# Windowed attention, mLSTM, then two layers of causal attention and gated FFN

A Trainium2 kernel in raw Bass, and a series of changes to it. Each change is traced through the code, then its result is given.

The kernel keeps 4096 tokens of width 128 on chip and runs them through phases: `load_phase`, `window_attention`, `mlstm`, and `causal_attention` and `gated_ffn` for each layer. In every phase after `load_phase` each engine that takes part runs its own `step(i, ...)` under `sweep`, a software pipeline in which `live(i, lag, N)` selects the group or tile `i - lag` that a stage works on. Groups hold four 128-token tiles, so there are 8 groups, while `causal_attention` goes through 32 single tiles. Data passes between engines through SBUF and PSUM tensors, and within a phase order between engines comes from semaphores: `.then_inc` on the producing instruction and a counted `wait_ge` on the consumer's queue. Some buffers have two slots chosen by parity, and the others are guarded by waits on the reader's count before they are rewritten.

## The inputs

The reference program's inputs, by name, type and shape:

~~~text
x: float32 [64, 64, 128]
ctx_1024: float32 [64, 64, 128]
L0_attn_Wq: float32 [128, 128]
L0_attn_bq: float32 [128]
L0_attn_Wk: float32 [128, 128]
L0_attn_bk: float32 [128]
L0_attn_Wv: float32 [128, 128]
L0_attn_bv: float32 [128]
L0_attn_Wo: float32 [128, 128]
L0_attn_bo: float32 [128]
L0_xattn_igate_kernel: float32 [384, 4]
L0_xattn_igate_bias: float32 [4]
L0_xattn_fgate_kernel: float32 [384, 4]
L0_xattn_fgate_bias: float32 [4]
L0_xattn_rms_scale: float32 [32]
L0_ffn_wqkv: float32 [2, 128, 1536]
L0_ffn_q_scale: float32 [2, 64]
L0_ffn_k_scale: float32 [2, 64]
L0_ffn_wo: float32 [2, 512, 128]
L0_ffn_ln_g: float32 [2, 128]
L0_ffn_ln_b: float32 [2, 128]
L0_ffn_w1: float32 [2, 128, 682]
L0_ffn_b1: float32 [2, 682]
L0_ffn_w2: float32 [2, 341, 128]
L0_ffn_b2: float32 [2, 128]
~~~

## The kernel

This version passes the check below. Parts that the changes do not touch are left out, as marked.

~~~python
from contextlib import ExitStack
import numpy as np
import concourse.bass as bass
from concourse import mybir
F32 = mybir.dt.float32
F32R = mybir.dt.float32r
BF16 = mybir.dt.bfloat16
ALU = mybir.AluOpType
ACT = mybir.ActivationFunctionType
X_AXIS = mybir.AxisListType.X
P = 128
NSEQ, SEQ, D = 64, 64, 128
TOKENS = NSEQ * SEQ
TILES = TOKENS // P
GT = 4
GROUPS = TILES // GT
GN = GT * P
GS = GN // SEQ
AH, AHD, WIN = 16, 8, 5
HALF = WIN // 2
PADSEQ = SEQ + 2 * HALF
MH, MHD = 4, 32
LH, LHD = 8, 64
INNER = LH * LHD
HID = 341
HCH = (128, 128, 85)
DEPTH = 2
NEG = -1e30
LN_EPS = 1e-5
CONSTS = {}
_at = 0
for _name, _n in (("ident", 128), ("headsum", AH), ("winmask", WIN * AH), ("causal", SEQ), ("keyquery", SEQ),
                  ("tri", 128), ("negfold", SEQ), ("sameseq", 128), ("shift", 128), ("rot", 4 * LHD), ("eps", 4),
                  ("seqstart", 128)):
    CONSTS[_name] = (_at, _at + _n)
    _at += _n
NCONST = _at
def ahead(n):
    return not isinstance(n, int) or n > 0
def wait(eng, sem, n):
    if ahead(n):
        eng.wait_ge(sem, n)
def live(i, lag, n):
    return not isinstance(i, int) or 0 <= i - lag < n
def sweep(eng, n, lag, unroll, step):
    first = -(-(lag) // unroll) * unroll
    for i in range(first):
        step(i, i % unroll)
    with eng.Fori(first // unroll, n // unroll) as u:
        for k in range(unroll):
            step(u * unroll + k if unroll > 1 else u, k)
    for i in range(n, n + lag):
        step(i, i % unroll)
def group_rows(x, g):
    return x[:, bass.ds(g * GT, GT), :]
class Semaphores:
    def __init__(self, nc):
        self.nc, self.all = nc, []
    def __call__(self, name):
        self.all.append(self.nc.alloc_semaphore(name))
        return self.all[-1]
    def clear(self):
        self.nc.clear_and_free_semaphores(self.all)
        self.nc.all_engine_barrier()
def apart(eng, sem):
    eng.sem_inc(sem, 1)
class Norm:
    def __init__(self, sb, sem, tag):
        self.stats = sb(f"{tag}_stats", [P, GT, 12])
        self.meanvar = sb(f"{tag}_meanvar", [P, GT, 2])
        self.logvar = sb(f"{tag}_logvar", [P, GT])
        self.rstd = sb(f"{tag}_rstd", [P, GT])
        self.s_stats = sem(f"{tag}_stats_done")
        self.s_meanvar = sem(f"{tag}_meanvar_done")
        self.s_logvar = sem(f"{tag}_logvar_done")
        self.s_rstd = sem(f"{tag}_rstd_done")
        self.s_apart = sem(f"{tag}_apart")
def norm_stats(dve, nm, x, g):
    for j in range(GT):
        dve.bn_stats(nm.stats[:, j, 0:6], x[:, g * GT + j, :]).then_inc(nm.s_stats, 1)
    dve.wait_ge(nm.s_stats, (g + 1) * GT)
    apart(dve, nm.s_apart)
    for j in range(GT):
        dve.bn_aggr(nm.meanvar[:, j, :], nm.stats[:, j, 0:6]).then_inc(nm.s_meanvar, 1)
def norm_rstd(act, nm, eps, g):
    act.wait_ge(nm.s_meanvar, (g + 1) * GT)
    act.activation(nm.logvar[:, :], nm.meanvar[:, :, 1], ACT.Ln, bias=eps).then_inc(nm.s_logvar, 1)
    act.wait_ge(nm.s_logvar, g + 1)
    act.activation(nm.rstd[:, :], nm.logvar[:, :], ACT.Exp, scale=-0.5).then_inc(nm.s_rstd, 1)
def norm_apply(dve, nm, out, x, g, s_out):
    dve.wait_ge(nm.s_rstd, g + 1)
    for j in range(GT):
        dve.tensor_scalar(out(j), x[:, g * GT + j, :], nm.meanvar[:, j, 0:1], nm.rstd[:, j:j + 1],
                          ALU.subtract, ALU.mult).then_inc(s_out, 1)
def load_phase(nc, t, dram):
    with ExitStack() as ctx:
        sem = Semaphores(nc)
        ctx.callback(sem.clear)
        s_const, s_x, s_zero, s_cast = sem("const_loaded"), sem("x_loaded"), sem("pads_zeroed"), sem("masks_cast")
        s_w, s_kv, s_tab = sem("weights_loaded"), sem("kv_gates_summed"), sem("ctx_ones_set")
        block = ctx.enter_context(nc.Block())
        @block.sync
        def _(sp):
            sp.dma_start(t["const"][:], dram["const"]).then_inc(s_const, 16)
            for g in range(GROUPS):
                src = dram["x"].rearrange("(t p) f -> p t f", p=P)[:, g * GT:(g + 1) * GT, :]
                sp.dma_start(t["X"][:, g * GT:(g + 1) * GT, :], src).then_inc(s_x, 16)
            sp.wait_ge(s_x, 16 * GROUPS)
        @block.scalar
        def _(act):
            n = 0
            for name in ("wq", "wk", "wv", "wo", "abias", "bo", "gate_q", "gate_k", "gate_v", "gate_bias",
                         "rms", "winspread"):
                act.dma_start(t[name][:], dram[name]).then_inc(s_w, 16)
                n += 16
            act.wait_ge(s_w, n)
            n = 0
            for name in ("wqkv", "lwo", "qks", "w1", "w2", "ffncols", "b2"):
                for layer in range(DEPTH):
                    act.dma_start(t[name][layer][:], dram[f"{name}{layer}"]).then_inc(t["s_layers"], 16)
                    n += 16
            t["layers_loaded"] = n
        @block.gpsimd
        def _(pool):
            pool.memset(t["kpad"][:], 0.0).then_inc(s_zero, 1)
            pool.memset(t["vpad"][:], 0.0).then_inc(s_zero, 1)
            pool.memset(t["ctxpad"][:], 1.0).then_inc(s_zero, 1)
            pool.memset(t["qdiag"][:], 0.0).then_inc(s_zero, 1)
        @block.vector
        def _(dve):
            c = t["c"]
            dve.wait_ge(s_const, 16)
            dve.tensor_copy(t["ident16"][:], c("ident")).then_inc(s_cast, 1)
            dve.tensor_copy(t["causal16"][:],
                            c("causal").unsqueeze(1).broadcast_to([P, 8, SEQ])).then_inc(s_cast, 1)
            dve.tensor_copy(t["keyquery16"][:],
                            c("keyquery").unsqueeze(1).broadcast_to([P, 8, SEQ])).then_inc(s_cast, 1)
            dve.wait_ge(s_w, 16 * 12)
            dve.tensor_tensor(t["gate_kv"][:], t["gate_k"][:], t["gate_v"][:], ALU.add).then_inc(s_kv, 1)
            dve.tensor_scalar(t["rms1"][:], t["rms"][:], 1.0, None, ALU.add).then_inc(s_kv, 1)
def window_attention(nc, t):
    with ExitStack() as ctx:
        def sb(name, shape, dt=F32):
            return ctx.enter_context(nc.sbuf_tensor(name, shape, dt))
        def ps(name, shape):
            return ctx.enter_context(nc.psum_tensor(name, shape, F32))
        sem = Semaphores(nc)
        ctx.callback(sem.clear)
        X, c = t["X"], t["c"]
        kpad, vpad = t["kpad"], t["vpad"]
        nm = Norm(sb, sem, "an")
        h = sb("a_h", [P, GT, D])
        hT = sb("a_hT", [P, GN])
        q = sb("a_q", [P, GS, SEQ])
# ... lines 155 to 174 left out
        s_exp, s_sum, s_inv, s_pn = sem("a_exp_done"), sem("a_sum_done"), sem("a_inverse_done"), sem("a_probs_ready")
        s_pturned, s_pT = sem("a_probs_turned"), sem("a_pT_ready")
        s_spread, s_pv, s_acc = sem("a_probs_spread"), sem("a_pv_ready"), sem("a_sum_of_pv")
        s_out, s_res, s_bias = sem("a_out_done"), sem("a_residual_done"), sem("a_bias_added")
        eps = c("eps")[:, 0:1]
        maskb = c("winmask").unsqueeze(1).broadcast_to([P, GT, WIN * AH])
        N = GROUPS
        LAG = 3
        block = ctx.enter_context(nc.Block())
        @block.tensor
        def _(pe):
            def step(i, _):
# ... lines 187 to 205 left out
                if live(i, 1, N):
                    g = i - 1
                    pe.wait_ge(s_h, GT * (g + 1))
                    wait(pe, s_pT, g - 1)
                    for j in range(GT):
                        mm = pe.transpose(ps_turn[:, j * P:(j + 1) * P], h[:, j, :], c("ident"))
# ... lines 212 to 216 left out
                if live(i, 2, N):
# ... lines 218 to 224 left out
                    mm.then_inc(s_pturned, 1)
                    pe.wait_ge(s_pT, g + 1)
                    for w in range(WIN):
                        wait(pe, s_pv, WIN * g + w - 1)
# ... lines 229 to 232 left out
        def _(act):
            act.preload_act_table_set("natural_log_exp_and_others")
            def step(i, _):
                if live(i, 2, N):
                    g = i - 2
                    act.wait_ge(s_sub, g + 1)
                    act.activation(prob[:], score[:], ACT.Exp, scale=float(AHD) ** -0.5).then_inc(s_exp, 1)
                if live(i, 1, N):
                    g = i - 1
                    act.wait_ge(s_turned, g + 1)
                    act.activation(hT[:], ps_turn[:], ACT.Copy).then_inc(s_hT, 1)
                    act.wait_ge(s_qkv, 3 * g + 1)
                    wait(act, s_prod_d, 3 * g)
                    wait(act, s_prod_p, 2 * g)
                    act.activation(q[:], ps_qkv[:, 0, :].rearrange("p (s t) -> p s t", t=SEQ), ACT.Identity,
                                   bias=t["abias"][:, 0:1]).then_inc(s_q, 1)
                    act.wait_ge(s_qkv, 3 * g + 2)
                    act.activation(kpad[:, :, HALF:HALF + SEQ],
                                   ps_qkv[:, 1, :].rearrange("p (s t) -> p s t", t=SEQ), ACT.Identity,
                                   bias=t["abias"][:, 1:2]).then_inc(s_k, 1)
                    act.wait_ge(s_qkv, 3 * g + 3)
                    act.activation(vpad[:, bass.ds(g * GS, GS), HALF:HALF + SEQ],
                                   ps_qkv[:, 2, :].rearrange("p (s t) -> p s t", t=SEQ), ACT.Identity,
                                   bias=t["abias"][:, 2:3]).then_inc(s_v, 1)
                if live(i, 2, N):
                    g = i - 2
                    act.wait_ge(s_pturned, g + 1)
                    act.activation(pT[:], ps_turn[0:WIN * AH, :], ACT.Copy).then_inc(s_pT, 1)
                if live(i, 0, N):
                    norm_rstd(act, nm, eps, i)
            sweep(act, N, LAG, 1, step)
        def window_product(eng, w, s):
            eng.tensor_tensor(prod[:, w, :].rearrange("p (s t) -> p s t", t=SEQ), q[:], kpad[:, :, w:w + SEQ],
                              ALU.mult).then_inc(s, 1)
        @block.vector
        def _(dve):
            def step(i, _):
                if live(i, 2, N):
# ... lines 271 to 277 left out
                    dve.tensor_reduce(smax[:], score[:].rearrange("p j w h -> p j h w"), X_AXIS,
                                      ALU.max).then_inc(s_max, 1)
                    dve.wait_ge(s_max, g + 1)
                    dve.tensor_tensor(score[:], score[:], smax[:].unsqueeze(2).broadcast_to([P, GT, WIN, AH]),
# ... lines 282 to 321 left out
        def _(pool):
            def step(i, _):
                if live(i, 1, N):
                    g = i - 1
                    pool.wait_ge(s_q, g + 1)
                    pool.wait_ge(s_k, g + 1)
                    wait(pool, s_sc, g)
                    for w in range(3, WIN):
                        window_product(pool, w, s_prod_p)
                    pool.wait_ge(s_h, GT * (g + 1))
                    pool.tensor_tensor(group_rows(X, g), group_rows(X, g),
                                       t["bo"][:].unsqueeze(1).broadcast_to([P, GT, D]), ALU.add).then_inc(s_bias, 1)
                if live(i, 2, N):
                    g = i - 2
                    wait(pool, s_out, g)
                    sums = [acc[:, 0, :], acc[:, 1, :], acc[:, 2, :], attnT[:, :]]
                    for w in range(1, WIN):
                        pool.wait_ge(s_pv, WIN * g + w + 1)
                        if w > 1:
                            pool.wait_ge(s_acc, 4 * g + w - 1)
                        pool.tensor_tensor(sums[w - 1], pv[:, 0, :] if w == 1 else sums[w - 2], pv[:, w, :],
                                           ALU.add).then_inc(s_acc, 1)
            sweep(pool, N, LAG, 1, step)
def mlstm(nc, t, dram):
    with ExitStack() as ctx:
        def sb(name, shape, dt=F32):
            return ctx.enter_context(nc.sbuf_tensor(name, shape, dt))
        def ps(name, shape):
            return ctx.enter_context(nc.psum_tensor(name, shape, F32))
        sem = Semaphores(nc)
        ctx.callback(sem.clear)
        X, Y, c = t["X"], t["Y"], t["c"]
        ctxpad, qdiag = t["ctxpad"], t["qdiag"]
        GH = GT * MH
        nm, ny = Norm(sb, sem, "bn"), Norm(sb, sem, "yn")
        h = sb("b_h", [P, GT, D])
        ctx_in = sb("b_ctx", [P, 2, GT, D])
# ... lines 359 to 380 left out
        G0, C0, U0, M0 = 0, 64, 128, 256
        s_ctx, s_pad = [sem("b_ctx_loaded0"), sem("b_ctx_loaded1")], sem("b_ctxpad_ready")
        s_h, s_turned, s_qT, s_cT, s_qdiag = (sem(f"b_{n}") for n in
                                              ("h_ready", "turned", "qT_ready", "cT_ready", "qdiag_ready"))
        s_gate, s_gsb, s_fabs, s_fexp, s_fln, s_logf = (sem(f"b_{n}") for n in
                                                        ("gates_done", "gates_ready", "fabs", "fexp", "fln", "logf"))
        s_cs, s_u, s_csum, s_uT, s_scan, s_mT, s_umax, s_negm, s_floor = (
            sem(f"b_{n}") for n in ("cs_done", "u_ready", "csum_ready", "uT_done", "scan_done", "umax_turned",
                                    "umax_ready", "negm_ready", "floor_ready"))
        s_spread, s_mbc, s_dlog, s_decay, s_st, s_weight, s_av = (
            sem(f"b_{n}") for n in ("spread_ready", "decay_log_done", "decay_log_ready", "decay_ready",
                                    "scores_done", "weights_ready", "output_done"))
        s_norm, s_neps, s_inv, s_ho, s_hsq, s_ms, s_lms, s_rms, s_hn, s_hr, s_x, s_y = (
            sem(f"b_{n}") for n in ("norm", "norm_eps", "inverse", "ho", "ho_squared", "meansquare", "log_ms",
                                    "rms", "hn_ready", "hr_ready", "x_updated", "y_ready"))
        s_apart, s_apart_pool = sem("b_apart"), sem("b_apart_pool")
        N, LAG = GROUPS, 3
        block = ctx.enter_context(nc.Block())
        @block.sync
        def _(sp):
            def step(i, par):
                if live(i, 0, N):
                    wait(sp, s_turned, i - 1)
                    wait(sp, s_pad, i - 1)
                    sp.dma_start(ctx_in[:, par, :, :], dram["ctx"].rearrange("(t p) f -> p t f", p=P)[
                        :, bass.ds(i * GT, GT), :]).then_inc(s_ctx[par], 16)
            sweep(sp, N, LAG, 2, step)
        def ctx_count(g, par):
            return 16 * (g // 2 + 1) if isinstance(g, int) else (g - par + 2) * 8
        @block.tensor
        def _(pe):
            def step(i, par):
# ... lines 413 to 422 left out
                if live(i, 1, N):
                    g = i - 1
                    pe.wait_ge(s_h, GT * (g + 1))
                    pe.wait_ge(s_ctx[1 - par], ctx_count(g, 1 - par))
                    wait(pe, s_qdiag, 4 * g)
                    wait(pe, s_cT, g)
# ... lines 429 to 433 left out
                if live(i, 2, N):
                    g = i - 2
                    wait(pe, s_weight, 2 * g)
                    for j in range(GT):
                        for s in range(2):
# ... lines 439 to 455 left out
                def output(tiles):
                    for j in tiles:
                        for hd in range(MH):
                            for s in range(2):
                                at = (j % 2) * MH * (MHD + 1) + hd * (MHD + 1)
                                mm = pe.matmul(ps_decay[s * SEQ:(s + 1) * SEQ, j // 2, at:at + MHD + 1],
                                               weight[s * SEQ:(s + 1) * SEQ, j * MH + hd, :],
                                               ctxpad[s * SEQ:(s + 1) * SEQ, par, j, hd, :], start=True, stop=True)
                    mm.then_inc(s_av, 1)
                if live(i, 2, N):
                    g = i - 2
                    pe.wait_ge(s_weight, 2 * (g + 1))
                    pe.wait_ge(s_pad, g + 1)
                    apart(pe, s_apart)
                    output((0, 1))
                if live(i, 1, N):
                    g = i - 1
                    pe.wait_ge(s_logf, g + 1)
                    pe.matmul(ps_small[:, C0:C0 + GH], c("tri"), logf[:], start=True, stop=True).then_inc(s_cs, 1)
                if live(i, 2, N):
                    output((2, 3))
                if live(i, 1, N):
                    g = i - 1
                    pe.wait_ge(s_u, g + 1)
                    pe.wait_ge(s_csum, g + 1)
                    pe.transpose(ps_small[0:GH, U0:U0 + P], u[:, 1 - par, :], c("ident")).then_inc(s_uT, 1)
                    pe.wait_ge(s_scan, g + 1)
                    apart(pe, s_apart)
                    pe.transpose(ps_small[:, M0:M0 + GH], umaxT[:], c("ident")[0:GH, 0:GH]).then_inc(s_mT, 1)
            sweep(pe, N, LAG, 2, step)
        @block.scalar
        def _(act):
            act.preload_act_table_set("natural_log_exp_and_others")
            eps, one = c("eps")[:, 0:1], c("eps")[:, 2:3]
            small_eps = c("eps")[:, 1:2]
            def step(i, par):
                if live(i, 2, N):
                    g = i - 2
                    act.wait_ge(s_dlog, 2 * (g + 1))
                    wait(act, s_weight, 2 * g)
                    act.activation(decay[:], decay_log[:], ACT.Exp).then_inc(s_decay, 1)
                if live(i, 1, N):
                    g = i - 1
                    act.wait_ge(s_turned, g + 1)
                    wait(act, s_gate, g)
                    act.activation(qT[:], ps_turn[:, 0, :], ACT.Copy).then_inc(s_qT, 1)
                    wait(act, s_st, 2 * (g - 1))
                    act.activation(cT[:, 1 - par, :], ps_turn[:, 1, :], ACT.Copy).then_inc(s_cT, 1)
                    for hd in range(MH):
                        rows = slice(hd * MHD, (hd + 1) * MHD)
                        act.activation(qdiag[rows, 1 - par, :, hd, :],
                                       ps_turn[rows, 0, :].rearrange("p (s t) -> p s t", t=SEQ),
                                       ACT.Copy).then_inc(s_qdiag, 1)
                    act.wait_ge(s_gsb, g + 1)
                    wait(act, s_logf, g)
                    act.activation(fabs[:], gate[:, :, MH:2 * MH], ACT.Abs).then_inc(s_fabs, 1)
                    act.wait_ge(s_fabs, g + 1)
                    act.activation(fexp[:], fabs[:], ACT.Exp, scale=-1.0).then_inc(s_fexp, 1)
                    act.wait_ge(s_fexp, g + 1)
                    act.activation(fln[:], fexp[:], ACT.Ln, bias=one).then_inc(s_fln, 1)
                if live(i, 0, N):
                    norm_rstd(act, nm, eps, i)
                if live(i, 2, N):
                    g = i - 2
                    act.wait_ge(s_ho, g + 1)
                    wait(act, s_ms, g)
                    act.activation(hsq[:], ho[:], ACT.Square).then_inc(s_hsq, 1)
                    act.wait_ge(s_ms, g + 1)
                    act.activation(lms[:], ms[:], ACT.Ln, bias=small_eps, scale=1.0 / MHD).then_inc(s_lms, 1)
                    act.wait_ge(s_lms, g + 1)
                    wait(act, s_hn, g)
                    act.activation(rms[:], lms[:], ACT.Exp, scale=-0.5).then_inc(s_rms, 1)
                if live(i, 1, N):
                    g = i - 1
                    act.wait_ge(s_negm, g + 1)
                    wait(act, s_norm, g - 1)
                    act.activation(floor[:, 1 - par, :], negm[:], ACT.Exp).then_inc(s_floor, 1)
                if live(i, 3, N):
                    norm_rstd(act, ny, eps, i - 3)
            sweep(act, N, LAG, 2, step)
        @block.vector
        def _(dve):
            def step(i, par):
                if live(i, 2, N):
# ... lines 540 to 550 left out
                if live(i, 2, N):
# ... lines 552 to 554 left out
                    for b in range(2):
                        dve.wait_ge(s_st, 2 * g + b + 1)
                        dve.scalar_tensor_tensor(out=weight[:, b * 8:(b + 1) * 8, :].rearrange("p x t -> p (x t)"),
                                                 in0=ps_score[:, b, :], scalar=float(MHD) ** -0.5,
                                                 in1=decay[:, b * 8:(b + 1) * 8, :].rearrange("p x t -> p (x t)"),
                                                 op0=ALU.mult, op1=ALU.mult).then_inc(s_weight, 1)
                if live(i, 1, N):
                    g = i - 1
# ... lines 563 to 581 left out
                    dve.tensor_tensor_scan(umaxT[:], c("seqstart")[0:GH, :], ps_small[0:GH, U0:U0 + P], 0.0,
                                           ALU.add, ALU.max).then_inc(s_scan, 1)
                    dve.wait_ge(s_mT, g + 1)
                    wait(dve, s_spread, g)
# ... lines 586 to 590 left out
                if live(i, 2, N):
# ... lines 592 to 595 left out
                    dve.tensor_tensor(norm[:].rearrange("p (b x) -> p b x", b=2), out[:, :, :, MHD],
                                      floor[:, par, :].rearrange("p (b x) -> p b x", b=2), ALU.max).then_inc(s_norm, 1)
                    dve.wait_ge(s_norm, g + 1)
                    dve.tensor_scalar(norm_eps[:], norm[:], 1e-6, None, ALU.add).then_inc(s_neps, 1)
# ... lines 600 to 629 left out
            sweep(dve, N, LAG, 2, step)
        @block.gpsimd
        def _(pool):
            def step(i, par):
                if live(i, 1, N):
                    g = i - 1
                    pool.wait_ge(s_ctx[1 - par], ctx_count(g, 1 - par))
                    wait(pool, s_av, 2 * (g - 1))
                    apart(pool, s_apart_pool)
                    pool.tensor_scalar(ctxpad[:, 1 - par, :, :, 0:MHD],
                                       ctx_in[:, 1 - par, :, :].rearrange("p j (h d) -> p j h d", d=MHD),
                                       1.0, None, ALU.mult).then_inc(s_pad, 1)
                    pool.wait_ge(s_umax, g + 1)
                    wait(pool, s_mbc, g)
                    pool.tensor_tensor(spread[:], c("negfold").unsqueeze(1).broadcast_to([P, GH, SEQ]),
                                       umax[:].unsqueeze(2).broadcast_to([P, GH, SEQ]), ALU.mult).then_inc(s_spread, 1)
                if live(i, 2, N):
                    g = i - 2
                    pool.wait_ge(s_hn, g + 1)
                    wait(pool, s_x, g)
                    pool.tensor_tensor(hr[:], hn[:], t["rms1"][:].unsqueeze(1).broadcast_to([P, GH, MHD]),
                                       ALU.mult).then_inc(s_hr, 1)
                    pool.wait_ge(s_hr, g + 1)
                    pool.tensor_tensor(group_rows(X, g), group_rows(X, g),
                                       hr[:].rearrange("p (j h) d -> p j (h d)", j=GT), ALU.add).then_inc(s_x, 1)
            sweep(pool, N, LAG, 2, step)
def causal_attention(nc, t, layer):
    with ExitStack() as ctx:
        def sb(name, shape, dt=F32):
            return ctx.enter_context(nc.sbuf_tensor(f"c{layer}_{name}", shape, dt))
        def ps(name, shape):
            return ctx.enter_context(nc.psum_tensor(f"c{layer}_{name}", shape, F32))
        phase_sems = Semaphores(nc)
        ctx.callback(phase_sems.clear)
        def sem(name):
            return phase_sems(f"c{layer}_{name}")
        Y, c = t["Y"], t["c"]
        wqkv, wo, qks = t["wqkv"][layer], t["lwo"][layer], t["qks"][layer]
        HT = LHD // 2
        w_hi, w_lo = sb("w_hi", [P, 3 * INNER], F32R), sb("w_lo", [P, 3 * INNER], F32R)
        costab, sintab = sb("costab", [P, 2, LHD]), sb("sintab", [P, 2, LHD])
        xin = sb("xin", [P, D])
# ... lines 672 to 693 left out
        s_qkv, s_qk, s_v, s_sq, s_rcos, s_rsin = (sem(n) for n in ("qkv_done", "qk_ready", "v_ready", "sq_ready",
                                                                   "rcos_ready", "rsin_ready"))
        s_ss, s_ssc, s_lss, s_inv, s_rsum, s_rot = (sem(n) for n in ("ss_ready", "ss_clipped", "log_ss", "inv_ready",
                                                                     "rsum_ready", "rot_ready"))
        s_rturned, s_qkT, s_sc, s_max, s_sub, s_exp = (sem(n) for n in ("rot_turned", "qkT_ready", "scores_done",
                                                                        "max_ready", "shifted", "exp_ready"))
        s_sum, s_sinv, s_pn, s_pturned, s_pT, s_av, s_oT, s_y, s_res = (
            sem(n) for n in ("sum_ready", "sum_inverse", "probs_ready", "probs_turned", "pT_ready", "output_done",
                             "oT_ready", "y_done", "residual_done"))
        s_apart = sem("apart")
        N, LAG = TILES, 3
        block = ctx.enter_context(nc.Block())
        @block.tensor
        def _(pe):
            pe.wait_ge(s_whi, 1)
            pe.wait_ge(s_wlo, 1)
            def step(i, par):
                if live(i, 1, N):
                    g = i - 1
                    pe.wait_ge(s_xlo, g + 1)
                    for n in range(3):
                        wait(pe, s_qk if n < 2 else s_v, 2 * (g - 1) + n + 1 if n < 2 else g)
                        cols = slice(n * INNER, (n + 1) * INNER)
                        pe.matmul(ps_qkv[:, n, :], x_hi[:], w_hi[:, cols], start=True, stop=False)
# ... lines 718 to 727 left out
                if live(i, 2, N):
                    g = i - 2
                    pe.wait_ge(s_rot, g + 1)
                    wait(pe, s_qkT, 2 * g)
                    for x in range(LH):
                        mm = pe.transpose(ps_qkT[:, x // 4, (x % 4) * P:(x % 4 + 1) * P],
                                          rot[:, 2 * x:2 * x + 2, :].rearrange("p s k -> p (s k)"), c("ident"))
                        if x % 4 == 3:
                            mm.then_inc(s_rturned, 1)
                if live(i, 3, N):
                    g = i - 3
                    pe.wait_ge(s_pT, g + 1)
                    pe.wait_ge(s_v, g + 1)
                    wait(pe, s_res, g)
                    apart(pe, s_apart)
                    for x in range(LH // 2):
                        for s, bank in ((0, ps_o0), (1, ps_o1)):
                            for e in range(2):
                                mm = pe.matmul(bank[e * LHD:(e + 1) * LHD, x * SEQ:(x + 1) * SEQ],
                                               v[s * SEQ:(s + 1) * SEQ, (1 - par),
                                                 (2 * x + e) * LHD:(2 * x + e + 1) * LHD],
# ... lines 749 to 751 left out
                if live(i, 2, N):
                    g = i - 2
                    pe.wait_ge(s_qkT, 2 * (g + 1))
                    if live(i, 3, N):
                        pe.wait_ge(s_pT, g)
                    elif not isinstance(i, int) or i < 3:
                        pass
# ... lines 759 to 781 left out
        def _(act):
            act.preload_act_table_set("natural_log_exp_and_others")
            act.wait_ge(s_zero, 1)
            def step(i, par):
# ... lines 786 to 796 left out
                if live(i, 3, N):
                    g = i - 3
                    act.wait_ge(s_pturned, g + 1)
                    act.activation(pT[:], ps_score[:], ACT.Copy).then_inc(s_pT, 1)
                if live(i, 2, N):
                    g = i - 2
# ... lines 803 to 826 left out
                if live(i, 1, N):
# ... lines 828 to 830 left out
                    act.wait_ge(s_lss, g + 1)
                    wait(act, s_rot, g)
                    act.activation(inv[:], lss[:], ACT.Exp, scale=-0.5).then_inc(s_inv, 1)
                if live(i, 2, N):
# ... lines 835 to 840 left out
        def _(dve):
# ... lines 842 to 853 left out
            def step(i, par):
# ... lines 855 to 861 left out
                if live(i, 1, N):
# ... lines 863 to 874 left out
                    wait(dve, s_lss, g)
                    dve.tensor_scalar(ssc[:], ss[:], 1e-24, None, ALU.max).then_inc(s_ssc, 1)
                if live(i, 2, N):
                    g = i - 2
                    dve.wait_ge(s_sc, g + 1)
                    flat = ps_score[:].rearrange("p (h k) -> p h k", k=SEQ)
                    dve.tensor_reduce(smax[:], flat, X_AXIS, ALU.max).then_inc(s_max, 1)
                    dve.wait_ge(s_max, g + 1)
                    wait(dve, s_exp, g)
# ... lines 884 to 897 left out
        def _(pool):
            def step(i, par):
                if live(i, 3, N):
                    g = i - 3
                    pool.wait_ge(s_sinv, g + 1)
                    wait(pool, s_pturned, g)
                    pool.tensor_tensor(pnorm[:], prob[:], sinv[:].unsqueeze(2).broadcast_to([P, LH, SEQ]),
                                       ALU.mult).then_inc(s_pn, 1)
                if live(i, 0, N):
                    wait(pool, s_xturned, i)
                    pool.tensor_copy(xin[:], Y[:, i, :]).then_inc(s_xin, 1)
                if live(i, 1, N):
                    g = i - 1
                    pool.wait_ge(s_rcos, g + 1)
                    pool.wait_ge(s_rsin, 2 * (g + 1))
                    wait(pool, s_rot, g)
                    pool.tensor_tensor(rsum[:], rcos[:], rsin[:], ALU.add).then_inc(s_rsum, 1)
                    pool.wait_ge(s_rsum, g + 1)
                    pool.wait_ge(s_inv, g + 1)
                    wait(pool, s_rturned, 2 * g)
                    pool.tensor_tensor(rot[:], rsum[:], inv[:].unsqueeze(2).broadcast_to([P, 2 * LH, LHD]),
                                       ALU.mult).then_inc(s_rot, 1)
            sweep(pool, N, LAG, 2, step)
def gated_ffn(nc, t, dram, layer):
    last = layer == DEPTH - 1
    with ExitStack() as ctx:
        def sb(name, shape, dt=F32):
            return ctx.enter_context(nc.sbuf_tensor(f"f{layer}_{name}", shape, dt))
        def ps(name, shape):
            return ctx.enter_context(nc.psum_tensor(f"f{layer}_{name}", shape, F32))
        phase_sems = Semaphores(nc)
        ctx.callback(phase_sems.clear)
        def sem(name):
            return phase_sems(f"f{layer}_{name}")
        X, Y, c = t["X"], t["Y"], t["c"]
        w1, w2, cols, b2 = t["w1"][layer], t["w2"][layer], t["ffncols"][layer], t["b2"][layer]
        H2 = D // 2
        nm = Norm(sb, sem, "n")
        w_hi, w_lo = sb("w_hi", [P, 2 * HID], F32R), sb("w_lo", [P, 2 * HID], F32R)
        h = sb("h", [P, GT, D])
# ... lines 938 to 947 left out
        s_shift, s_h, s_turned, s_hT, s_hhi, s_hlo = (sem(n) for n in ("shifted", "h_ready", "h_turned", "hT_ready",
                                                                       "h_hi_ready", "h_lo_ready"))
        s_a, s_g, s_gelu, s_gated, s_out, s_bias, s_bias2, s_res = (
            sem(n) for n in ("a_done", "g_done", "gelu_ready", "gated_ready", "out_done", "bias_added", "x_added",
                             "residual_done"))
        s_store = sem("stored")
        N, LAG = GROUPS, 2
        NCH = len(HCH)
        block = ctx.enter_context(nc.Block())
        if last:
            @block.sync
            def _(sp):
                def step(i, _):
                    if live(i, 2, N):
                        g = i - 2
                        sp.wait_ge(s_res, g + 1)
                        dst = dram["out"].rearrange("(t p) f -> p t f", p=P)
                        sp.dma_start(dst[:, bass.ds(g * GT, GT), :], group_rows(Y, g)).then_inc(s_store, 16)
# ... lines 966 to 968 left out
        def _(pe):
            pe.wait_ge(s_whi, 1)
            pe.wait_ge(s_wlo, 1)
            def step(i, _):
                if live(i, 1, N):
                    g = i - 1
                    pe.wait_ge(s_h, 2 * GT * (g + 1))
                    wait(pe, s_hT, g)
                    for j in range(GT):
                        mm = pe.transpose(ps_turn[:, j * P:(j + 1) * P], h[:, j, :], c("ident"))
                    mm.then_inc(s_turned, 1)
                if live(i, 2, N):
                    g = i - 2
                    pe.wait_ge(s_gated, NCH * (g + 1))
                    wait(pe, s_res, g)
                    for j in range(GT):
                        for n, m in enumerate(HCH):
                            mm = pe.matmul(ps_out[:, j, :], act_in[0:m, n, j * P:(j + 1) * P], w2[0:m, n, :],
                                           start=(n == 0), stop=(n == NCH - 1))
                    mm.then_inc(s_out, 1)
                if live(i, 1, N):
                    g = i - 1
                    pe.wait_ge(s_hlo, g + 1)
                    for n, m in enumerate(HCH):
                        for bank, at, done, used in ((ps_g, HID, s_g, s_gelu), (ps_a, 0, s_a, s_gated)):
                            wait(pe, used, NCH * g + max(n - 1, 0))
                            part = slice(at + n * P, at + n * P + m)
                            out = bank[0:m, n % 2, :]
                            pe.matmul(out, w_hi[:, part], h_hi[:], start=True, stop=False)
                            pe.matmul(out, w_hi[:, part], h_lo[:], start=False, stop=False)
                            pe.matmul(out, w_lo[:, part], h_hi[:], start=False, stop=True).then_inc(done, 1)
                if live(i, 0, N):
                    wait(pe, s_h, 2 * GT * i)
                    pe.matmul(ps_shift[:, 0:GT * H2], c("shift"), Y[:, bass.ds(i * GT, GT), H2:D],
                              start=True, stop=True).then_inc(s_shift, 1)
            sweep(pe, N, LAG, 1, step)
        @block.scalar
        def _(act):
            def step(i, _):
                if live(i, 1, N):
                    g = i - 1
                    act.wait_ge(s_turned, g + 1)
                    wait(act, s_hlo, g)
                    act.activation(hT[:], ps_turn[:], ACT.Identity, bias=cols[:, 7:8],
                                   scale=cols[:, 6:7]).then_inc(s_hT, 1)
                    for n, m in enumerate(HCH):
                        act.wait_ge(s_g, NCH * g + n + 1)
                        wait(act, s_gated, NCH * g + max(n - 1, 0))
                        act.activation(gelu[0:m, n % 2, :], ps_g[0:m, n % 2, :], ACT.Gelu,
                                       bias=cols[0:m, 3 + n:4 + n]).then_inc(s_gelu, 1)
                if live(i, 0, N):
                    act.preload_act_table_set("natural_log_exp_and_others")
                    norm_rstd(act, nm, c("eps")[:, 0:1], i)
            sweep(act, N, LAG, 1, step)
        @block.vector
        def _(dve):
# ... lines 1025 to 1027 left out
            def step(i, _):
                if live(i, 1, N):
                    g = i - 1
                    dve.wait_ge(s_hT, g + 1)
                    wait(dve, s_a, NCH * g)
                    dve.tensor_copy(h_hi[:], hT[:]).then_inc(s_hhi, 1)
                    dve.wait_ge(s_hhi, g + 1)
                    dve.tensor_tensor(h_lo[:], hT[:], h_hi[:].bitcast(F32), ALU.subtract).then_inc(s_hlo, 1)
                if live(i, 2, N):
                    g = i - 2
                    dve.wait_ge(s_out, g + 1)
                    dve.wait_ge(s_bias2 if last else s_bias, g + 1)
                    dve.tensor_tensor(group_rows(Y, g), ps_out[:], group_rows(Y, g), ALU.add).then_inc(s_res, 1)
                if live(i, 1, N):
                    g = i - 1
                    wait(dve, s_out, g)
                    for n, m in enumerate(HCH):
                        dve.wait_ge(s_a, NCH * g + n + 1)
                        dve.wait_ge(s_gelu, NCH * g + n + 1)
                        dve.scalar_tensor_tensor(out=act_in[0:m, n, :], in0=ps_a[0:m, n % 2, :],
                                                 scalar=cols[0:m, n:n + 1], in1=gelu[0:m, n % 2, :],
                                                 op0=ALU.add, op1=ALU.mult).then_inc(s_gated, 1)
                if live(i, 0, N):
                    wait(dve, s_h, 2 * GT * i)
                    dve.wait_ge(s_shift, i + 1)
                    for j in range(GT):
                        dve.bn_stats(nm.stats[:, j, 0:6], Y[:, i * GT + j, 0:H2]).then_inc(nm.s_stats, 1)
                        dve.bn_stats(nm.stats[:, j, 6:12], ps_shift[:, j * H2:(j + 1) * H2]).then_inc(nm.s_stats, 1)
                    dve.wait_ge(nm.s_stats, 2 * GT * (i + 1))
                    apart(dve, nm.s_apart)
                    for j in range(GT):
                        dve.bn_aggr(nm.meanvar[:, j, :], nm.stats[:, j, :]).then_inc(nm.s_meanvar, 1)
                    dve.wait_ge(nm.s_rstd, i + 1)
                    wait(dve, s_turned, i)
                    for j in range(GT):
                        for half, src in ((0, Y[:, i * GT + j, 0:H2]), (1, ps_shift[:, j * H2:(j + 1) * H2])):
                            dve.tensor_scalar(h[:, j, half * H2:(half + 1) * H2], src, nm.meanvar[:, j, 0:1],
                                              nm.rstd[:, j:j + 1], ALU.subtract, ALU.mult).then_inc(s_h, 1)
# ... lines 1066 to 1068 left out
            def step(i, _):
                if live(i, 1, N):
                    g = i - 1
                    pool.wait_ge(s_h, 2 * GT * (g + 1))
                    pool.tensor_tensor(group_rows(Y, g), group_rows(Y, g),
                                       b2[:].unsqueeze(1).broadcast_to([P, GT, D]), ALU.add).then_inc(s_bias, 1)
                    if last:
                        pool.wait_ge(s_bias, g + 1)
                        pool.tensor_tensor(group_rows(Y, g), group_rows(Y, g), group_rows(X, g),
                                           ALU.add).then_inc(s_bias2, 1)
            sweep(pool, N, LAG, 1, step)
def build(nc, dram):
    with ExitStack() as ctx:
        def sb(name, shape, dt=F32):
            return ctx.enter_context(nc.sbuf_tensor(name, shape, dt))
# ... lines 1084 to 1102 left out
        for name, shape in (("wqkv", [P, 3 * INNER]), ("lwo", [P, LH // 2, D]), ("qks", [P, 2, LHD]),
                            ("w1", [P, 2 * HID]), ("w2", [P, len(HCH), D]), ("ffncols", [P, 8]), ("b2", [P, D])):
            t[name] = [sb(f"{name}{layer}", shape) for layer in range(DEPTH)]
        t["s_layers"] = ctx.enter_context(nc.semaphore("layer_weights_loaded"))
        load_phase(nc, t, dram)
# ... lines 1108 to 1112 left out
def shape_constants():
# ... lines 1114 to 1116 left out
    def put(name, a):
        out[:, CONSTS[name][0]:CONSTS[name][1]] = a
# ... lines 1119 to 1129 left out
    put("eps", np.tile(np.array([LN_EPS, 1e-6, 1.0, 0.0], np.float32), (P, 1)))
# ... lines 1131 to 1140 left out
    put("rot", np.tile(np.concatenate([cos * scale, cos / scale, sin * scale, sin / scale], 1), (2, 1)))
# ... lines 1142 to 1145 left out
def kernel(**inputs):
    import concourse.bacc as bacc
    from concourse.bass_utils import run_bass_kernel_spmd
    def arr(name):
        return np.asarray(inputs[name])
# ... lines 1151 to 1184 left out
    for name, a in ins.items():
        a = np.ascontiguousarray(a)
        arrays[f"in_{name}"] = a
        dram[name] = nc.dram_tensor(f"in_{name}", list(a.shape), mybir.dt.from_np(a.dtype), kind="ExternalInput").ap()
    dram["out"] = nc.dram_tensor("out", [TOKENS, D], F32, kind="ExternalOutput").ap()
# ... lines 1190 to 1193 left out
~~~

## The check

Each version is built for the chip and then run in the instruction-level simulator with its race detector on. The run must end, and the outputs must be finite and agree with the reference within bounds. A version can fail by a data race (a PSUM bank conflict among them), a semaphore race, a deadlock, NaN or inf, wrong values, a read of memory that it has not written, or a refusal by the build. The simulator fills memory that was never written with NaN and refuses most reads of bytes that still belong to an earlier tile.

## Change 1, to the kernel above

This one passes the check and is taken as given; a later change starts from it.

~~~diff
--- before.py
+++ after.py
@@ -659,10 +659,8 @@
             return ctx.enter_context(nc.sbuf_tensor(f"c{layer}_{name}", shape, dt))
         def ps(name, shape):
             return ctx.enter_context(nc.psum_tensor(f"c{layer}_{name}", shape, F32))
-        phase_sems = Semaphores(nc)
-        ctx.callback(phase_sems.clear)
         def sem(name):
-            return phase_sems(f"c{layer}_{name}")
+            return ctx.enter_context(nc.semaphore(f"c{layer}_{name}"))
         Y, c = t["Y"], t["c"]
         wqkv, wo, qks = t["wqkv"][layer], t["lwo"][layer], t["qks"][layer]
         HT = LHD // 2
@@ -700,7 +698,6 @@
         s_sum, s_sinv, s_pn, s_pturned, s_pT, s_av, s_oT, s_y, s_res = (
             sem(n) for n in ("sum_ready", "sum_inverse", "probs_ready", "probs_turned", "pT_ready", "output_done",
                              "oT_ready", "y_done", "residual_done"))
-        s_apart = sem("apart")
         N, LAG = TILES, 3
         block = ctx.enter_context(nc.Block())
         @block.tensor
@@ -739,7 +736,6 @@
                     pe.wait_ge(s_pT, g + 1)
                     pe.wait_ge(s_v, g + 1)
                     wait(pe, s_res, g)
-                    apart(pe, s_apart)
                     for x in range(LH // 2):
                         for s, bank in ((0, ps_o0), (1, ps_o1)):
                             for e in range(2):
~~~

## Change 2, to the kernel above

~~~diff
--- before.py
+++ after.py
@@ -925,10 +925,8 @@
             return ctx.enter_context(nc.sbuf_tensor(f"f{layer}_{name}", shape, dt))
         def ps(name, shape):
             return ctx.enter_context(nc.psum_tensor(f"f{layer}_{name}", shape, F32))
-        phase_sems = Semaphores(nc)
-        ctx.callback(phase_sems.clear)
         def sem(name):
-            return phase_sems(f"f{layer}_{name}")
+            return ctx.enter_context(nc.semaphore(f"f{layer}_{name}"))
         X, Y, c = t["X"], t["Y"], t["c"]
         w1, w2, cols, b2 = t["w1"][layer], t["w2"][layer], t["ffncols"][layer], t["b2"][layer]
         H2 = D // 2
@@ -991,9 +989,9 @@
                     pe.wait_ge(s_hlo, g + 1)
                     for n, m in enumerate(HCH):
                         for bank, at, done, used in ((ps_g, HID, s_g, s_gelu), (ps_a, 0, s_a, s_gated)):
-                            wait(pe, used, NCH * g + max(n - 1, 0))
+                            wait(pe, used, NCH * g + n - 1)
                             part = slice(at + n * P, at + n * P + m)
-                            out = bank[0:m, n % 2, :]
+                            out = bank[0:m, n % 2, :] if n < 2 else bank[0:m, 0, :]
                             pe.matmul(out, w_hi[:, part], h_hi[:], start=True, stop=False)
                             pe.matmul(out, w_hi[:, part], h_lo[:], start=False, stop=False)
                             pe.matmul(out, w_lo[:, part], h_hi[:], start=False, stop=True).then_inc(done, 1)
@@ -1013,7 +1011,7 @@
                                    scale=cols[:, 6:7]).then_inc(s_hT, 1)
                     for n, m in enumerate(HCH):
                         act.wait_ge(s_g, NCH * g + n + 1)
-                        wait(act, s_gated, NCH * g + max(n - 1, 0))
+                        wait(act, s_gated, NCH * g + n - 1)
                         act.activation(gelu[0:m, n % 2, :], ps_g[0:m, n % 2, :], ACT.Gelu,
                                        bias=cols[0:m, 3 + n:4 + n]).then_inc(s_gelu, 1)
                 if live(i, 0, N):
@@ -1054,7 +1052,6 @@
                         dve.bn_stats(nm.stats[:, j, 0:6], Y[:, i * GT + j, 0:H2]).then_inc(nm.s_stats, 1)
                         dve.bn_stats(nm.stats[:, j, 6:12], ps_shift[:, j * H2:(j + 1) * H2]).then_inc(nm.s_stats, 1)
                     dve.wait_ge(nm.s_stats, 2 * GT * (i + 1))
-                    apart(dve, nm.s_apart)
                     for j in range(GT):
                         dve.bn_aggr(nm.meanvar[:, j, :], nm.stats[:, j, :]).then_inc(nm.s_meanvar, 1)
                     dve.wait_ge(nm.s_rstd, i + 1)
~~~

In `gated_ffn`, semaphores come from `nc.semaphore` contexts, the slot-reuse waits use `n - 1` unclamped, the PSUM slice is respelled, and the `apart` before `bn_aggr` goes. Two things are to be checked: whether slot 0 of `ps_g`, `ps_a` and `gelu` is fully read before each group's first chunk rewrites it, and whether semaphores taken after the phase start at zero.

`NCH` is 3, and chunks 0, 1, 2 use slots 0, 1, 0; the new slice spells the same slots. Only n = 0 gets a different count, 3g - 1 for 3g, so that wait no longer covers chunk 2 of group g - 1, the last user of slot 0. In step i = g + 1, however, the tensor engine has already passed `pe.wait_ge(s_gated, NCH * (g + 1))` for group i - 2, which asks for 3g. That says chunk 2 has been read from `ps_a` and `gelu`; and since each product follows `dve.wait_ge(s_gelu, NCH * g + n + 1)`, `ps_g` has been read too. The scalar engine rewrites `gelu` only after `act.wait_ge(s_g, NCH * g + n + 1)`, raised by a matmul behind that same wait. Group 0 has no earlier user. Slot 0 is safe.

The semaphores enter `ctx` before the block, so the block closes first, and semaphores taken after the phase likely start at zero. Without `apart`, `bn_aggr` still waits for 8 increments per group, one from each of 8 `bn_stats`.

Verdict: it passes the check.

Result: the version passed the check.

## Change 3, to the kernel above

~~~diff
--- before.py
+++ after.py
@@ -63,7 +63,7 @@
         self.nc.clear_and_free_semaphores(self.all)
         self.nc.all_engine_barrier()
 def apart(eng, sem):
-    eng.sem_inc(sem, 1)
+    eng.wait_ge(sem, 1)
 class Norm:
     def __init__(self, sb, sem, tag):
         self.stats = sb(f"{tag}_stats", [P, GT, 12])
@@ -74,12 +74,11 @@
         self.s_meanvar = sem(f"{tag}_meanvar_done")
         self.s_logvar = sem(f"{tag}_logvar_done")
         self.s_rstd = sem(f"{tag}_rstd_done")
-        self.s_apart = sem(f"{tag}_apart")
 def norm_stats(dve, nm, x, g):
     for j in range(GT):
         dve.bn_stats(nm.stats[:, j, 0:6], x[:, g * GT + j, :]).then_inc(nm.s_stats, 1)
+    apart(dve, nm.s_stats)
     dve.wait_ge(nm.s_stats, (g + 1) * GT)
-    apart(dve, nm.s_apart)
     for j in range(GT):
         dve.bn_aggr(nm.meanvar[:, j, :], nm.stats[:, j, 0:6]).then_inc(nm.s_meanvar, 1)
 def norm_rstd(act, nm, eps, g):
@@ -393,7 +392,6 @@
         s_norm, s_neps, s_inv, s_ho, s_hsq, s_ms, s_lms, s_rms, s_hn, s_hr, s_x, s_y = (
             sem(f"b_{n}") for n in ("norm", "norm_eps", "inverse", "ho", "ho_squared", "meansquare", "log_ms",
                                     "rms", "hn_ready", "hr_ready", "x_updated", "y_ready"))
-        s_apart, s_apart_pool = sem("b_apart"), sem("b_apart_pool")
         N, LAG = GROUPS, 3
         block = ctx.enter_context(nc.Block())
         @block.sync
@@ -464,9 +462,9 @@
                     mm.then_inc(s_av, 1)
                 if live(i, 2, N):
                     g = i - 2
+                    apart(pe, s_weight)
                     pe.wait_ge(s_weight, 2 * (g + 1))
                     pe.wait_ge(s_pad, g + 1)
-                    apart(pe, s_apart)
                     output((0, 1))
                 if live(i, 1, N):
                     g = i - 1
@@ -479,8 +477,8 @@
                     pe.wait_ge(s_u, g + 1)
                     pe.wait_ge(s_csum, g + 1)
                     pe.transpose(ps_small[0:GH, U0:U0 + P], u[:, 1 - par, :], c("ident")).then_inc(s_uT, 1)
+                    apart(pe, s_scan)
                     pe.wait_ge(s_scan, g + 1)
-                    apart(pe, s_apart)
                     pe.transpose(ps_small[:, M0:M0 + GH], umaxT[:], c("ident")[0:GH, 0:GH]).then_inc(s_mT, 1)
             sweep(pe, N, LAG, 2, step)
         @block.scalar
@@ -633,9 +631,9 @@
             def step(i, par):
                 if live(i, 1, N):
                     g = i - 1
+                    apart(pool, s_ctx[1 - par])
                     pool.wait_ge(s_ctx[1 - par], ctx_count(g, 1 - par))
                     wait(pool, s_av, 2 * (g - 1))
-                    apart(pool, s_apart_pool)
                     pool.tensor_scalar(ctxpad[:, 1 - par, :, :, 0:MHD],
                                        ctx_in[:, 1 - par, :, :].rearrange("p j (h d) -> p j h d", d=MHD),
                                        1.0, None, ALU.mult).then_inc(s_pad, 1)
@@ -700,7 +698,6 @@
         s_sum, s_sinv, s_pn, s_pturned, s_pT, s_av, s_oT, s_y, s_res = (
             sem(n) for n in ("sum_ready", "sum_inverse", "probs_ready", "probs_turned", "pT_ready", "output_done",
                              "oT_ready", "y_done", "residual_done"))
-        s_apart = sem("apart")
         N, LAG = TILES, 3
         block = ctx.enter_context(nc.Block())
         @block.tensor
@@ -736,10 +733,10 @@
                             mm.then_inc(s_rturned, 1)
                 if live(i, 3, N):
                     g = i - 3
+                    apart(pe, s_pT)
                     pe.wait_ge(s_pT, g + 1)
                     pe.wait_ge(s_v, g + 1)
                     wait(pe, s_res, g)
-                    apart(pe, s_apart)
                     for x in range(LH // 2):
                         for s, bank in ((0, ps_o0), (1, ps_o1)):
                             for e in range(2):
@@ -1053,8 +1050,8 @@
                     for j in range(GT):
                         dve.bn_stats(nm.stats[:, j, 0:6], Y[:, i * GT + j, 0:H2]).then_inc(nm.s_stats, 1)
                         dve.bn_stats(nm.stats[:, j, 6:12], ps_shift[:, j * H2:(j + 1) * H2]).then_inc(nm.s_stats, 1)
+                    apart(dve, nm.s_stats)
                     dve.wait_ge(nm.s_stats, 2 * GT * (i + 1))
-                    apart(dve, nm.s_apart)
                     for j in range(GT):
                         dve.bn_aggr(nm.meanvar[:, j, :], nm.stats[:, j, :]).then_inc(nm.s_meanvar, 1)
                     dve.wait_ge(nm.s_rstd, i + 1)
~~~

`apart` becomes a wait for at least 1 on an existing semaphore, its calls move ahead of the counted waits, and the dedicated `s_apart` semaphores are dropped. Two things are to be checked: whether each new wait is met by an increment that does not depend on the waiting engine getting past it, and whether the counted waits still order every following read, such as `bn_aggr` of `nm.stats`.

Each new wait for 1 is followed by a counted wait on the same semaphore: `(g + 1) * GT` or `2 * GT * (i + 1)` on `nm.s_stats`, `2 * (g + 1)` on `s_weight`, `g + 1` on `s_scan` and `s_pT`, `ctx_count` on `s_ctx`. All are at least 1, so the new wait adds no circle. The counted waits keep their places, so `bn_aggr` still follows every `bn_stats` of its group.

What differs is who raises the semaphore. All but `s_ctx` are raised by 1 from a compute instruction. `s_ctx[par]` is raised by `sp.dma_start(ctx_in[:, par, :, :], ...)` with `.then_inc(s_ctx[par], 16)`. As the Trainium skill says in "DMA: Bandwidth & Descriptors", engines post their +1 separately and only the full 16 means the data landed.

In step 1 the pool runs `apart(pool, s_ctx[1 - par])` for group 0. The count goes from 0 to 16 by parts, so the wait for 1 can pass in the middle of that transfer, which is a semaphore race. A chip would not be harmed, because the wait for 16 follows before `ctx_in` is read.

Verdict: it fails with a semaphore race.

Result: the version failed with a semaphore race.

~~~text
SemaphoreRace: Pool (I-2409) waits for semaphore $109 b_ctx_loaded0 >= 1, which can be met part-way through SP (I-944) (incremented it to 16): on hardware the wait may pass before all of it has landed.
~~~

## Change 4, on top of change 1

~~~diff
--- before.py
+++ after.py
@@ -530,6 +530,8 @@
                     act.wait_ge(s_negm, g + 1)
                     wait(act, s_norm, g - 1)
                     act.activation(floor[:, 1 - par, :], negm[:], ACT.Exp).then_inc(s_floor, 1)
+                if live(i, 0, N):
+                    norm_rstd(act, nm, eps, i)
                 if live(i, 3, N):
                     norm_rstd(act, ny, eps, i - 3)
             sweep(act, N, LAG, 2, step)
@@ -635,7 +637,6 @@
                     g = i - 1
                     pool.wait_ge(s_ctx[1 - par], ctx_count(g, 1 - par))
                     wait(pool, s_av, 2 * (g - 1))
-                    apart(pool, s_apart_pool)
                     pool.tensor_scalar(ctxpad[:, 1 - par, :, :, 0:MHD],
                                        ctx_in[:, 1 - par, :, :].rearrange("p j (h d) -> p j h d", d=MHD),
                                        1.0, None, ALU.mult).then_inc(s_pad, 1)
@@ -698,6 +699,7 @@
         s_sum, s_sinv, s_pn, s_pturned, s_pT, s_av, s_oT, s_y, s_res = (
             sem(n) for n in ("sum_ready", "sum_inverse", "probs_ready", "probs_turned", "pT_ready", "output_done",
                              "oT_ready", "y_done", "residual_done"))
+        s_apart = sem("apart")
         N, LAG = TILES, 3
         block = ctx.enter_context(nc.Block())
         @block.tensor
@@ -736,6 +738,7 @@
                     pe.wait_ge(s_pT, g + 1)
                     pe.wait_ge(s_v, g + 1)
                     wait(pe, s_res, g)
+                    apart(pe, s_apart)
                     for x in range(LH // 2):
                         for s, bank in ((0, ps_o0), (1, ps_o1)):
                             for e in range(2):
~~~

In `mlstm` the scalar step gains a second `norm_rstd` on `nm` and the pool loses an `apart`, while `causal_attention` regains `s_apart` and its increment. Two things are to be checked: whether `nm.s_logvar` and `nm.s_rstd` still count one per group, so that `g + 1` means group `g` is written, and whether the pool's remaining waits order its write of `ctxpad`.

`norm_rstd` raises `nm.s_logvar` and `nm.s_rstd` once per call, and step i now calls it twice for group i. In step 0 the blocks for lags 1, 2 and 3 are not live, so the scalar engine issues Ln, Exp, Ln, Exp with no other activation between. The first Exp reads `nm.logvar`; the second Ln writes it. Between the two stands only `act.wait_ge(nm.s_meanvar, (g + 1) * GT)`, a wait for 4 that the first call already passed. The wait on `s_logvar` for 1 covers the first Ln. The end of the first Exp raises `s_rstd`, which this engine does not wait on in `norm_rstd`. The second Ln's write is therefore unordered against the Exp's read: a data race.

The rewrite is meant to carry equal values, but the counts are a second fault. Two increments per group let the step 1 wait for 2 on `s_logvar` pass before group 1's Ln has finished. Step 0 is met first.

The pool's `ctxpad` write keeps its `s_ctx` wait and `wait(pool, s_av, 2 * (g - 1))`, both outputs of every group up to g - 2; that place holds.

Verdict: it fails with a data race.

Result: the version failed with a data race.

~~~text
RaceCondition: Single-core race (core 0)
WRITE(bn_logvar) without proper synchronization with prior op READ(bn_logvar) which is Activation instruction #92, but this WRITE is only synchronized with Activation instructions through #91.
Prior Instruction I-1505 : ACT Activation wait:S[bn_logvar_done]>=1 out=[dt.float32@bn_rstd_set:[[4, 128], [1, 4]]] in=[dt.float32@bn_logvar_set:[[4, 128], [1, 4]], 0, -0.5, 0] func=ActivationFunctionType.Exp  update:S[bn_rstd_done]++1
Current Instruction I-1507 : ACT Activation wait:S[bn_meanvar_done]>=4 out=[dt.float32@bn_logvar_set:[[4, 128], [1, 4]]] in=[dt.float32@bn_meanvar_set+1:[[8, 128], [2, 4]], dt.float32@const_set+1056:[[1188, 128], [1, 1]], 1, 0] func=ActivationFunctionType.Ln  update:S[bn_logvar_done]++1
~~~
